# Quantised self- and cross-attention, GELU-gated feed-forward, and a further attention

A Trainium2 kernel in raw Bass, and a series of changes to it. Each change is traced through the code, then its result is given.

The first part handles 16 sequences in phases of eight groups, two heads per group; from the second phase to the last but one the kinds alternate between the two quantised attentions, and 13 rounds of two phases run in a loop. In a group's turn PE issues the scores one group ahead, transposes the probabilities of two groups back and multiplies by values three groups back. The projections and transposes of neighbouring sequences, called fills, go between these steps through the two PSUM banks `PJ`, and `ORDER` lists them so that waits on `pj_filled` and `pj_emptied` can be counted. ACT does exponentials and bank releases, DVE maxima, probabilities, quantising and residuals, Pool small scalings and bias sums, and SP the DMAs, all ordered by counted semaphores. The second part runs the feed-forward in two halves of eight chunks, the second half together with a further attention.

## The inputs

The reference program's inputs, by name, type and shape:

~~~text
x: float32 [16, 256, 512]
ctx_1024: float32 [16, 256, 512]
L0_xattn_ln1_g: float32 [512]
L0_xattn_ln1_b: float32 [512]
L0_xattn_ln2_g: float32 [512]
L0_xattn_ln2_b: float32 [512]
L0_xattn_ln3_g: float32 [512]
L0_xattn_ln3_b: float32 [512]
L0_xattn_a1_wq: float32 [512, 512]
L0_xattn_a1_wk: float32 [512, 512]
L0_xattn_a1_wv: float32 [512, 512]
L0_xattn_a1_wo: float32 [512, 512]
L0_xattn_a1_bo: float32 [512]
L0_xattn_a2_wq: float32 [512, 512]
L0_xattn_a2_wk: float32 [512, 512]
L0_xattn_a2_wv: float32 [512, 512]
L0_xattn_a2_wo: float32 [512, 512]
L0_xattn_a2_bo: float32 [512]
L0_xattn_ff_w1: float32 [512, 4096]
L0_xattn_ff_b1: float32 [4096]
L0_xattn_ff_w2: float32 [2048, 512]
L0_xattn_ff_b2: float32 [512]
L0_xattn_d_q1: float32 [1]
L0_xattn_d_k1: float32 [1]
L0_xattn_d_v1: float32 [1]
L0_xattn_d_w1: float32 [1]
L0_xattn_d_q2: float32 [1]
L0_xattn_d_k2: float32 [1]
L0_xattn_d_v2: float32 [1]
L0_xattn_d_w2: float32 [1]
L1_xattn_ln1_w: float32 [512]
L1_xattn_ln1_b: float32 [512]
L1_xattn_ln2_w: float32 [512]
L1_xattn_ln2_b: float32 [512]
L1_xattn_Wq: float32 [512, 512]
L1_xattn_bq: float32 [512]
L1_xattn_Wk: float32 [512, 512]
L1_xattn_bk: float32 [512]
L1_xattn_Wv: float32 [512, 512]
L1_xattn_bv: float32 [512]
~~~

## The kernel

This version passes the check below. Parts that the changes do not touch are left out, as marked.

~~~python
from contextlib import ExitStack
import concourse.bass as bass
from concourse import mybir
P = 128
ALU = mybir.AluOpType
ACT = mybir.ActivationFunctionType
F32 = mybir.dt.float32
BF16 = mybir.dt.bfloat16
F32R = mybir.dt.float32r
AX_X = mybir.AxisListType.X
B, TOK, D = 16, 256, 512
TT = TOK // P
KC = D // P
H0, DH0 = 16, 32
H1, DH1 = 8, 64
FF = 2048
FC = FF // P
GROUPS = H0 // 2
EPS = 1e-5
SCALE0 = DH0 ** -0.5
SCALE1 = DH1 ** -0.5
ROUND = 12582912.0
QMIN, QMAX, WMAX = -128.0, 127.0, 255.0
NAMES = ["x", "ctx_1024"] + ["L0_xattn_" + n for n in (
# ... lines 25 to 28 left out
def build(nc, t, out):
    ctx = ExitStack()
    def sb(stack, name, shape, dt=F32):
        return stack.enter_context(nc.sbuf_tensor(name, shape, dt))
    def ps(stack, name, shape, dt=F32):
        return stack.enter_context(nc.psum_tensor(name, shape, dt))
    def sem(name):
        return ctx.enter_context(nc.semaphore(name))
    with ctx:
# ... lines 38 to 40 left out
        mid = nc.dram_tensor("mid_dram", (B, P, TT, D), F32).ap()
# ... lines 42 to 81 left out
        N_CONSTS = 16 * (len(cols) + 1 + 4 + 8)
        def w_view(w):
            return w.rearrange("(k p) n -> p k n", p=P)
# ... lines 85 to 87 left out
        def ln_stats(dve, s, src, n):
            for j in range(TT):
                nc.vector.bn_stats(bn[:, j, :], src[:, j, :]).then_inc(s["bn_stats_done"], 1)
            dve.wait_ge(s["bn_stats_done"], TT * (n + 1))
            nc.vector.memset(spacer[:], 0.0)
            for j in range(TT):
                nc.vector.bn_aggr(mv[:, j, :], bn[:, j, :]).then_inc(s["moments_done"], 1)
        def ln_rstd(pool, s, n):
            pool.wait_ge(s["moments_done"], TT * (n + 1))
            nc.gpsimd.tensor_tensor(vare[:], mv[:, :, 1], eps[:], ALU.add).then_inc(s["vare_done"], 1)
            pool.wait_ge(s["vare_done"], n + 1)
            nc.gpsimd.tensor_tensor(rstd[:], vare[:], neghalf[:], ALU.pow).then_inc(s["rstd_done"], 1)
        def ln_xhat(dve, s, src, dst, n):
            dve.wait_ge(s["rstd_done"], n + 1)
            for j in range(TT):
                nc.vector.tensor_scalar(dst[:, j, :], src[:, j, :], mv[:, j, 0:1], rstd[:, j:j + 1],
                                        ALU.subtract, ALU.mult).then_inc(s["xhat_done"], 1)
# ... lines 105 to 145 left out
        def affine_dve(dst, bank, j, g, b, done):
            for c in range(2):
                k = 2 * j + c
                last = nc.vector.tensor_scalar(dst[:, k, :], bank[:, c * TOK:(c + 1) * TOK], g[:, k:k + 1],
                                               b[:, k:k + 1], ALU.mult, ALU.add)
            last.then_inc(done, 1)
        PHASE2_FILLS = {0: [("q1", 0)], 1: [("q1", 1)], 2: [("k1", 0)], 3: [("k1", 1)], 4: [("o1", 0)],
                        5: [("o1", 1)], 6: [("v1", 0)], 7: [("ctxT", 0), ("ctxT", 1), ("v1", 1)]}
        PHASE1_FILLS = {0: [("h2T", 0), ("h2T", 1), ("k2", 0)], 1: [("q2", 0)], 2: [("q2", 1)], 3: [("k2", 1)],
                        4: [("o2", 0)], 5: [("o2", 1)], 6: [("v2", 0)], 7: [("hT", 0), ("hT", 1), ("v2", 1)]}
        def without(fills, *names):
            return {g: [f for f in fs if f[0] not in names] for g, fs in fills.items()}
        def listed(*phases):
            return [f for fills in phases for g in range(GROUPS) for f in fills.get(g, [])]
        def both(*names):
            return [(n, j) for n in names for j in range(2)]
        FIRST_FILLS = without(PHASE1_FILLS, "o2")
        ORDER = {
            "first": both("hT@0", "q1@0", "k1@0", "v1@0", "ctxT", "o1", "hT@1", "q1@1", "k1@1", "v1@1")
            + listed(FIRST_FILLS),
            "loop": listed(PHASE2_FILLS, PHASE1_FILLS),
            "peeled": listed(PHASE2_FILLS, without(PHASE1_FILLS, "hT")),
            "last": listed({4: [("o1", 0)], 5: [("o1", 1)], 7: both("ctxT")}) + both("o2")
            + listed(without(PHASE1_FILLS, "hT", "o2")) + both("o2@15"),
        }
        ROUNDS = B - 3
        def bank_of(stage, name, j):
            return 1 - j if name == "q2" else j
        def fills_of(stage, bank):
# ... lines 175 to 184 left out
        QUANTISED = ("q1", "k1", "v1", "q2", "k2", "v2")
        def kind_of(name):
            return name.split("@")[0]
        def quantised_before(stage, b, name, j):
            def those(s):
                return [f for f in ORDER[s] if kind_of(f[0]) in QUANTISED]
            n = those(stage).index((name, j))
            if stage != "first":
                n += len(those("first")) + len(those("loop")) * (b if stage == "loop" else ROUNDS)
            if stage == "last":
                n += len(those("peeled"))
            return n
        class Phase:
            def __init__(self, a, n, stage, b, fills, q_at, v_at, o_fill=None):
                self.a, self.n, self.stage, self.b, self.fills = a, n, stage, b, fills
                self.q_at, self.v_at, self.o_fill = q_at, v_at, o_fill
            def group(self, g):
                return GROUPS * self.n + g
            def steps(self, g):
                return self.fills.get(g, [])
        def at(stage, b, name, j):
            return (stage, b, name, j)
        def phase2(stage, b, n, fills, o_stage=None):
            if stage == "loop":
                base = 18 + 12 * b
            elif stage == "peeled":
                base = 18 + 12 * ROUNDS
            else:
                base = 18 + 12 * (ROUNDS + 1) + (6 if b == B - 1 else 0)
            return Phase(1, n, stage, b, fills, (base - 4, base - 2), base,
                         (stage, b, "o2" if isinstance(b, int) and b == B - 1 else "o1", 1))
        def phase1(stage, b, n, fills):
            base = 18 + 12 * (b if stage == "loop" else ROUNDS)
            return Phase(0, n, stage, b, fills, (base + 3, base + 4), base + 6, (stage, b, "o2", 1))
        TURNED = ("hT", "h2T", "ctxT")
        def turned_before(stage, b, name, j, kinds=TURNED):
            def those(s, fills=None):
                return [f[0] for f in (ORDER[s] if fills is None else fills)
                        if f[1] == 0 and kind_of(f[0]) in TURNED]
            n = 0
            if stage != "first":
                n += len(those("first")) + len(those("loop")) * (b if stage == "loop" else ROUNDS)
            if stage == "last":
                n += len(those("peeled"))
            here = those(stage, ORDER[stage][:ORDER[stage].index((name, j))])
            while here and kind_of(here[-1]) not in kinds:
                here.pop()
            return n + len(here)
        WEIGHTS = ("a1_wq", "a1_wk", "a1_wv", "a2_wk", "a2_wq", "a2_wv")
        W_CHUNKS = len(WEIGHTS) * KC
        STAGES = 2 * TT
        FIRST_CHUNKS = 3 * KC
        P_A = Phase(0, 0, "first", 0, {7: both("ctxT")}, (3, 4), 6)
        P_B = Phase(0, 1, "first", -1, FIRST_FILLS, (9, 10), 12, ("first", 0, "o1", 1))
        P_Y = phase2("last", B - 2, 30, {4: [("o1", 0)], 5: [("o1", 1)], 7: both("ctxT")})
        P_Z = phase2("last", B - 1, 31, {})
        def round_phases(stage, b):
            two_ = phase2(stage, b, 2 * b + 2, PHASE2_FILLS)
            fills = PHASE1_FILLS if stage == "loop" else without(PHASE1_FILLS, "hT")
            one_ = phase1(stage, b, 2 * b + 3, fills)
            if stage == "loop":
# ... lines 246 to 249 left out
        with ExitStack() as one:
# ... lines 251 to 278 left out
            S = [ps(one, f"S{i}", [P, 2, 2, TOK]) for i in range(2)]
            T = ps(one, "T", [P, 2, TT, TOK], BF16)
            O = ps(one, "O", [P, 2, TOK])
            PJ = [ps(one, f"PJ{i}", [P, 512]) for i in range(2)]
# ... lines 283 to 326 left out
            def wait_emptied(eng, where):
                eng.wait_ge(pj_emptied[bank_of(where[0], *where[2:])], before(*where) + 1)
            def ln_x1(b):
                return 2 * b + 2 if not (isinstance(b, int) and b == B - 1) else 2 * b + 1
            def ln_x(b):
                return 2 * b - 1
            def wait_weight(pe, name):
                pe.wait_ge(w_low_done, KC * (WEIGHTS.index(name) + 1))
            def pe_fill(pe, where):
                stage, b, name, j = where
                kind = kind_of(name)
                bank = bank_of(stage, name, j)
                n = before(*where)
                if not (isinstance(n, int) and n == 0):
                    pe.wait_ge(pj_emptied[bank], n)
                if kind == "hT" or kind == "h2T":
                    seq = {"hT@0": 0, "hT@1": 1, "hT": b + 3, "h2T": b + 1}[name]
                    m = 0 if name == "hT@0" else (1 if name == "hT@1" else (ln_x(seq) if kind == "hT" else ln_x1(seq)))
                    pe.wait_ge(ln["xhat_done"], TT * (m + 1))
                    ins = transpose_chunks(PJ[bank], xhat, j)
                elif kind == "ctxT":
                    seq = 0 if stage == "first" else b + 1
                    pe.wait_ge(ctx_loaded, 16 * (seq + 1))
                    ins = transpose_chunks(PJ[bank], ctx_in, j)
                elif kind in ("o1", "o2"):
                    if stage == "first":
                        done = 1
                    elif name == "o2@15":
                        done = 32
                    elif stage == "last":
                        done = 30 if kind == "o1" else 31
                    else:
                        done = 2 * b + (2 if kind == "o1" else 3)
                    pe.wait_ge(oT_done, 2 * done)
                    if stage == "first":
                        pe.wait_ge(wo_loaded[0], 16)
                    ins = by_token(PJ[bank], wo[0 if kind == "o1" else 1], oT, j)
                else:
                    from_ctx = kind in ("k2", "v2")
                    pe.wait_ge(turned_low_done, 2 * turned_before(*where, ("ctxT",) if from_ctx else ("hT", "h2T")))
                    w = "a" + kind[1] + "_w" + kind[0]
                    if stage == "first":
                        wait_weight(pe, w)
                    ins = (by_token_split if kind[0] == "v" else by_channel_split)(
                        PJ[bank], w1[w], ctxT if from_ctx else hT, j)
                ins.then_inc(pj_filled[bank], 1)
            def pe_scores(pe, ph, g):
                pe.wait_ge(quantised, ph.q_at[g // (GROUPS // 2)])
                if not (isinstance(ph.n, int) and ph.n == 0 and g < 2):
                    pe.wait_ge(exp_done, 4 * (ph.group(g) - 1))
                for i in range(2):
                    h = 2 * g + i
                    r = DH0 * (h % 4)
                    for qt in range(TT):
                        ins = nc.tensor.matmul(S[g % 2][:, i, qt, :],
                                               qT[ph.a][r:r + DH0, h // 4, qt * P:(qt + 1) * P],
                                               kT[ph.a][r:r + DH0, h // 4, :], start=True, stop=True)
                ins.then_inc(scores_done, 1)
            def pe_transpose_probs(pe, ph, g):
                n = ph.group(g)
                pe.wait_ge(prob_quantised, n + 1)
                if not (isinstance(n, int) and n == 0):
                    pe.wait_ge(pT_done, n)
                for i in range(2):
                    for qt in range(TT):
                        for kc in range(TT):
                            ins = nc.tensor.transpose(T[:, i, kc, qt * P:(qt + 1) * P],
                                                      pq[:, g % 2, 2 * i + qt, kc * P:(kc + 1) * P], ident16[:])
                ins.then_inc(prob_transposed, 1)
            def pe_pv(pe, ph, g):
                pe.wait_ge(pT_done, ph.group(g) + 1)
                if g == 0:
                    pe.wait_ge(quantised, ph.v_at)
                if g % (GROUPS // 2) == 0 and not (isinstance(ph.n, int) and ph.n == 0 and g == 0):
                    pe.wait_ge(oT_done, 2 * ph.n + g // (GROUPS // 2))
                for i in range(2):
                    h = 2 * g + i
                    r = DH0 * (h % 4)
                    for kc in range(TT):
                        ins = nc.tensor.matmul(O[r:r + DH0, (h // 4) % 2, :],
                                               vQ[ph.a][:, kc, h * DH0:(h + 1) * DH0],
                                               pT[:, g % 2, i, kc, :], start=(kc == 0), stop=(kc == TT - 1))
                ins.then_inc(pv_done, 1)
            def pe_phase(pe, ph, prev, nxt):
                for g in range(GROUPS):
                    if g + 1 < GROUPS:
                        pe_scores(pe, ph, g + 1)
                    elif nxt:
                        pe_scores(pe, nxt, 0)
                    fills = ph.steps(g)
                    for name, j in fills:
                        if kind_of(name) in ("hT", "h2T", "ctxT"):
                            pe_fill(pe, at(ph.stage, ph.b, name, j))
                    if g >= 2:
                        pe_transpose_probs(pe, ph, g - 2)
                    elif prev:
                        pe_transpose_probs(pe, prev, g + GROUPS - 2)
                    if g >= 3:
                        pe_pv(pe, ph, g - 3)
                    elif prev:
                        pe_pv(pe, prev, g + GROUPS - 3)
                    for name, j in fills:
                        if kind_of(name) not in ("hT", "h2T", "ctxT"):
                            pe_fill(pe, at(ph.stage, ph.b, name, j))
            def pe_drain(pe, ph):
                for g in range(3):
                    if g < 2:
                        pe_transpose_probs(pe, ph, g + GROUPS - 2)
                    pe_pv(pe, ph, g + GROUPS - 3)
            def act_shift(act, where):
                stage, b, name, j = where
                bank = bank_of(stage, name, j)
# ... lines 439 to 471 left out
            def act_pT(act, ph, g):
                n = ph.group(g)
                act.wait_ge(prob_transposed, n + 1)
                if not (isinstance(n, int) and n < 2):
                    act.wait_ge(pv_done, n - 1)
                nc.scalar.copy(pT[:, g % 2], T[:]).then_inc(pT_done, 1)
            def act_oT(act, ph, half):
                act.wait_ge(pv_done, ph.group((half + 1) * GROUPS // 2))
                if half == 0 and ph.o_fill:
                    wait_filled(act, ph.o_fill)
                nc.scalar.activation(oT[:, 2 * half:2 * half + 2, :], O[:], ACT.Copy,
                                     scale=wv_scale[:, ph.a:ph.a + 1]).then_inc(oT_done, 1)
            def late(ph, prev, g):
                p, s = (ph, g - 1) if g else (prev, GROUPS - 1)
                if p is None:
                    return []
                return [at(p.stage, p.b, n, j) for n, j in p.steps(s) if kind_of(n) not in ("hT", "h2T", "ctxT")]
            def transposed(ph, g, j):
                return [at(ph.stage, ph.b, n, i) for n, i in ph.steps(g)
                        if kind_of(n) in ("hT", "h2T", "ctxT") and i == j]
            def act_phase(act, ph, prev):
                for g in range(GROUPS):
# ... lines 494 to 500 left out
                        act_oT(act, ph, 0)
                    if g == 3 and prev:
                        act_oT(act, prev, 1)
                    for where in transposed(ph, g, 0):
                        act_transposed(act, where)
                    act_exp(act, ph, g)
                    if g >= 2:
                        act_pT(act, ph, g - 2)
                    elif prev:
                        act_pT(act, prev, g + GROUPS - 2)
            def act_drain(act, ph):
                for where in late(None, ph, 0):
                    act_shift(act, where)
                for g in range(2):
                    act_pT(act, ph, g + GROUPS - 2)
                act_oT(act, ph, 1)
            def dve_quantise(dve, where):
                stage, b, name, j = where
                n = quantised_before(*where)
                bank = bank_of(stage, name, j)
                wait_emptied(dve, where)
                nc.vector.tensor_scalar(shifted[:, bank, :], shifted[:, bank, :], ROUND + QMAX, ROUND + QMIN,
                                        ALU.min, ALU.max).then_inc(clipped, 1)
                dst = DEST[kind_of(name)]
                dst = dst[:, j, :] if name[0] == "v" else dst[:, 2 * j:2 * j + 2, :].rearrange("p c n -> p (c n)")
                dve.wait_ge(clipped, n + 1)
                nc.vector.tensor_scalar(dst, shifted[:, bank, :], ROUND, None, ALU.subtract).then_inc(quantised, 1)
            def dve_transposed(dve, where):
                stage, b, name, j = where
                n = turned_before(stage, b, name, 0)
                wait_filled(dve, where)
                if kind_of(name) == "ctxT":
                    nc.vector.tensor_copy(turned[:, 2:4, :], PJ[1][:].rearrange("p (c n) -> p c n", c=2)).then_inc(
                        pj_emptied[1], 1)
                else:
                    i = "2" if kind_of(name) == "h2T" else "1"
                    affine_dve(turned, PJ[1], 1, cols[f"ln{i}_g"], cols[f"ln{i}_b"], pj_emptied[1])
                wait_emptied(dve, where)
                parts = parts_of(where)
                nc.vector.tensor_copy(parts[:, 0, 2:4, :], turned[:, 2:4, :]).then_inc(turned_high_done, 1)
                dve.wait_ge(turned_high_done, 2 * (n + 1))
                nc.vector.tensor_tensor(parts[:, 1, 2:4, :], turned[:, 2:4, :], parts[:, 0, 2:4, :],
                                        ALU.subtract).then_inc(turned_low_done, 1)
            def dve_max(dve, ph, g):
                dve.wait_ge(scores_done, ph.group(g) + 1)
                nc.vector.tensor_reduce(negmax[:, g % 2, :], S[g % 2][:].rearrange("p i q n -> p (i q) n"), AX_X,
                                        ALU.max, negate=True).then_inc(max_done, 1)
            def dve_probs(dve, ph, g):
                n = ph.group(g)
                s = g % 2
                dve.wait_ge(dsum_done, n + 1)
                nc.vector.reciprocal(rsum[:, s, :], dsum[:, s, :]).then_inc(rsum_done, 1)
                dve.wait_ge(rsum_done, n + 1)
                for i in range(4):
                    nc.vector.tensor_scalar(e[:, s, i, :], e[:, s, i, :], rsum[:, s, i:i + 1], WMAX, ALU.mult,
                                            ALU.min).then_inc(prob_scaled, 1)
                dve.wait_ge(prob_scaled, 4 * (n + 1))
                if not (isinstance(n, int) and n < 2):
                    dve.wait_ge(prob_transposed, n - 1)
                nc.vector.tensor_scalar(pq[:, s], e[:, s], ROUND, ROUND, ALU.add,
                                        ALU.subtract).then_inc(prob_quantised, 1)
            def dve_residual(dve, where):
                stage, b, name, j = where
                seq = {"first": 0, "last": B - 1 if name in ("o1", "o2@15") else B - 2}.get(
                    stage, b + 1 if name == "o1" else b)
                wait_filled(dve, where)
                if name == "o1":
                    if j == 0:
                        dve.wait_ge(x_bo_done, seq + 1)
                        if stage != "first":
                            dve.wait_ge(x1_bo_done, seq)
                    src, dst = x_bo, x1
                else:
                    if j == 0:
                        dve.wait_ge(x1_bo_done, seq + 1)
                    src, dst = x2, x2
                nc.vector.tensor_tensor(dst[:, j, :], PJ[j][:], src[:, j, :], ALU.add).then_inc(pj_emptied[j], 1)
            def dve_ln_x1(dve, stage, b, m):
                for j in range(TT):
                    wait_emptied(dve, (stage, b, "o1", j))
                ln_stats(dve, ln, x1, m)
            def dve_phase(dve, ph, prev, nxt):
                for g in range(GROUPS):
# ... lines 584 to 586 left out
                    if g + 1 < GROUPS:
                        dve_max(dve, ph, g + 1)
                    elif nxt:
                        dve_max(dve, nxt, 0)
                    for where in transposed(ph, g, 1):
                        dve_transposed(dve, where)
                    if g:
                        dve_probs(dve, ph, g - 1)
                    elif prev:
                        dve_probs(dve, prev, GROUPS - 1)
                    for where in late(ph, prev, g):
                        (dve_quantise if kind_of(where[2]) in QUANTISED else dve_residual)(dve, where)
                    if ("o1", 1) in ph.steps(5):
                        if g == 6:
                            dve_ln_x1(dve, ph.stage, ph.b, ln_x1(ph.b + 1))
                        if g == 7:
                            ln_xhat(dve, ln, x1, xhat, ln_x1(ph.b + 1))
                    if ("hT", 1) in ph.steps(7):
                        if g == 3:
                            dve.wait_ge(x_loaded, 16 * (ph.b + 4))
                            ln_stats(dve, ln, x_in, ln_x(ph.b + 3))
                        if g == 5:
                            ln_xhat(dve, ln, x_in, xhat, ln_x(ph.b + 3))
            def dve_drain(dve, ph):
                dve_probs(dve, ph, GROUPS - 1)
                for where in late(None, ph, 0):
                    dve_quantise(dve, where)
            def pool_bias(pool, ph, g):
                pool.wait_ge(max_done, ph.group(g) + 1)
                nc.gpsimd.tensor_tensor(bias[:, g % 2, :], negmax[:, g % 2, :], qk_scale4[:, ph.a, :],
                                        ALU.mult).then_inc(bias_done, 1)
            def pool_dsum(pool, ph, g):
                pool.wait_ge(exp_done, 4 * (ph.group(g) + 1))
                nc.gpsimd.tensor_tensor(dsum[:, g % 2, :], sums[:, g % 2, :], delta_w4[:, ph.a, :],
                                        ALU.mult).then_inc(dsum_done, 1)
            def pool_x_bo(pool, b):
                pool.wait_ge(x_loaded, 16 * (b + 1))
                for j in range(TT):
                    ins = nc.gpsimd.tensor_tensor(x_bo[:, j, :], x_in[:, j, :], rows["a1_bo"][:], ALU.add)
                ins.then_inc(x_bo_done, 1)
            def pool_x1_bo(pool, b):
                pool.wait_ge(x2_stored, 16 * b + 1)
                for j in range(TT):
                    ins = nc.gpsimd.tensor_tensor(x2[:, j, :], x1[:, j, :], rows["a2_bo"][:], ALU.add)
                ins.then_inc(x1_bo_done, 1)
            def pool_turned_low(pool, where):
                n = turned_before(*where)
                pool.wait_ge(turned_high_done, 2 * (n + 1))
                parts = parts_of(where)
                nc.gpsimd.tensor_tensor(parts[:, 1, 0:2, :], turned[:, 0:2, :], parts[:, 0, 0:2, :],
                                        ALU.subtract).then_inc(turned_low_done, 1)
            def pool_phase(pool, ph, nxt):
                for g in range(GROUPS):
                    if g + 1 < GROUPS:
                        pool_bias(pool, ph, g + 1)
                    elif nxt:
                        pool_bias(pool, nxt, 0)
                    for where in transposed(ph, g, 0):
                        pool_turned_low(pool, where)
                    if ph.a == 1 and g == 2 and ("o1", 1) in ph.steps(5):
                        pool_x1_bo(pool, ph.b)
                    pool_dsum(pool, ph, g)
                    if g == 6 and ("o1", 1) in ph.steps(5):
                        ln_rstd(pool, ln, ln_x1(ph.b + 1))
                        if ph.stage != "last":
                            for j in range(TT):
                                wait_emptied(pool, (ph.stage, ph.b, "o1", j))
                            pool_x_bo(pool, ph.b + 2)
                    if g == 3 and ("hT", 1) in ph.steps(7):
                        ln_rstd(pool, ln, ln_x(ph.b + 3))
            DELTA = {"q1": 0, "k1": 1, "v1": 2, "q2": 4, "k2": 5, "v2": 6}
            DEST = {"q1": qT[0], "k1": kT[0], "v1": vQ[0], "q2": qT[1], "k2": kT[1], "v2": vQ[1]}
            HEAVY0 = [("first", 0, n, j) for n in ("q1@0", "k1@0", "v1@0") for j in range(2)]
            HEAVY1 = [("first", 0, n, j) for n in ("q1@1", "k1@1", "v1@1") for j in range(2)]
            TAIL = [("last", B - 2, n, j) for g in range(GROUPS)
                    for n, j in without(PHASE1_FILLS, "hT", "o2").get(g, [])]
            with nc.Block() as block:
                @block.sync
                def _(sp):
# ... lines 666 to 676 left out
                    sp.dma_start(wo[1][:], w_view(t["a2_wo"])).then_inc(wo_loaded[1], 16)
                    sp.wait_ge(ln["xhat_done"], TT)
                    sp.wait_ge(x_bo_done, 1)
                    sp.dma_start(x_in[:], x_v[1]).then_inc(x_loaded, 16)
                    wait_filled(sp, ("first", 0, "ctxT", 1))
                    sp.dma_start(ctx_in[:], ctx_v[1]).then_inc(ctx_loaded, 16)
                    sp.wait_ge(ln["xhat_done"], 2 * TT)
                    sp.wait_ge(x_bo_done, 2)
                    sp.dma_start(x_in[:], x_v[2]).then_inc(x_loaded, 16)
                    def store(stage, b, name="o2"):
                        for j in range(TT):
                            wait_emptied(sp, (stage, b, name, j))
                        sp.dma_start(mid[B - 1 if name == "o2@15" else b], x2[:]).then_inc(x2_stored, 16)
                    with sp.Fori(0, ROUNDS) as b:
                        sp.wait_ge(x_bo_done, b + 3)
                        sp.dma_start(x_in[:], x_v[b + 3]).then_inc(x_loaded, 16)
                        wait_filled(sp, ("loop", b, "ctxT", 1))
                        sp.dma_start(ctx_in[:], ctx_v[b + 2]).then_inc(ctx_loaded, 16)
                        store("loop", b)
                    wait_filled(sp, ("peeled", ROUNDS, "ctxT", 1))
                    sp.dma_start(ctx_in[:], ctx_v[B - 1]).then_inc(ctx_loaded, 16)
                    store("peeled", ROUNDS)
# ... lines 699 to 702 left out
                def _(pool):
# ... lines 704 to 719 left out
                    for j in range(TT):
                        wait_emptied(pool, ("first", 0, "o1", j))
                    pool_x_bo(pool, 1)
                    pool_turned_low(pool, ("first", 0, "hT@1", 0))
# ... lines 724 to 875 left out
                        pe_fill(pe, ("last", B - 2, "o2@15", j))
        HC = FC // 2
        with ExitStack() as both_halves:
            w2 = {n: sb(both_halves, "w_" + n, [P, KC, D]) for n in ("Wq", "Wk", "Wv")}
            part = nc.dram_tensor("part_dram", (B, P, TT, D), F32).ap()
            late_w_loaded = sem("late_w_loaded")
            for half in range(2):
              attends = half == 1
              tag = "AB"[half]
              with ExitStack() as two:
                up = sb(two, "up" + tag, [P, HC, 2, KC, 2, P], F32R)
                down = sb(two, "down" + tag, [P, HC, 2, D], F32R)
                stage = sb(two, "stage" + tag, [P, 3, 1024])
                stage_up = stage[:, 0:2, :].rearrange("p s (g k n) -> p s g k n", g=2, k=KC)
                stage_down = stage[:, 2, :].rearrange("p (s d) -> p s d", s=2)
                e4 = stage[:, 0, :].rearrange("p (s t n) -> p s t n", s=2, t=TT)
# ... lines 892 to 914 left out
                AG = [ps(two, f"AG{i}{tag}", [P, 512]) for i in range(2)]
                Y = [ps(two, f"Y{i}{tag}", [P, 512]) for i in range(2)]
                XT = [ps(two, f"XT{i}{tag}", [P, 512]) for i in range(2)]
# ... lines 918 to 951 left out
                STATS_AT, TURN_AT = (4, None) if attends else (3, 6)
                BASE_UNIT = 16 if attends else 1
                FILLS = (0, 1, 2, 3) + (("k", "v", "q") if attends else ())
                def fill2(b, name):
                    return len(FILLS) * b + FILLS.index(name)
                LNS = ("cT", "h3T'", "h4T") if attends else ("h3T'",)
                def ln_no(b, name, last=False):
                    if name == "h3T":
                        return 0
                    return 1 + len(LNS) * b + LNS.index(name) - (1 if last and name == "h4T" else 0)
                def pe_turn(pe, b, name, j, last=False):
                    n = ln_no(b, name, last)
                    pe.wait_ge(xt_emptied[j], n)
                    pe.wait_ge(ln4["xhat_done"], TT * (n + 1))
                    transpose_chunks(XT[j], xhatB if name in ("h3T", "h3T'") else xhatA, j).then_inc(xt_filled[j], 1)
                def pe_project(pe, b, name, j, last=False):
                    pe.wait_ge(ag_emptied[j], fill2(b, name))
                    for i in range(2):
                        pe.wait_ge(xt_emptied[i], ln_no(b, "h4T" if name == "q" else "cT", last) + 1)
                    if name == "v":
                        ins = by_token(AG[j], w2["Wv"], cT, j)
# ... lines 973 to 975 left out
                def pe_up(pe, b, f):
# ... lines 977 to 984 left out
                    ins.then_inc(ag_filled[j], 1)
                def pe_down(pe, b, f):
                    pe.wait_ge(mid_low_done, HC * b + f + 1)
                    if f == 0:
                        pe.wait_ge(x3_done, TT * b)
                    for tt in range(TT):
                        ins = split_matmul(Y[tt][:], lambda l: mid_parts[:, f % 2, l, tt * P:(tt + 1) * P],
                                           lambda r: down[:, f, r, :], f == 0, f == HC - 1)
                    ins.then_inc(down_done, 1)
# ... lines 994 to 1005 left out
                def pe_transpose4(pe, b, h):
                    n = H1 * b + h
                    pe.wait_ge(exp4_done, TT * (n + 1))
                    if h >= 1:
                        pe.wait_ge(p4T_done, n)
                    for qt in range(TT):
                        for kc in range(TT):
                            ins = nc.tensor.transpose(T4[:, kc, qt * P:(qt + 1) * P],
                                                      e4[:, h % 2, qt, kc * P:(kc + 1) * P], ident[:])
                    ins.then_inc(probs4_transposed, 1)
                def pe_pv4(pe, b, h):
                    n = H1 * b + h
                    pe.wait_ge(p4T_done, n + 1)
                    for qt in range(TT):
                        for kc in range(TT):
                            ins = nc.tensor.matmul(O4[qt][:, h * DH1:(h + 1) * DH1],
                                                   p4T[:, h % 2, kc, qt * P:(qt + 1) * P],
                                                   v4[:, kc, h * DH1:(h + 1) * DH1], start=(kc == 0),
                                                   stop=(kc == TT - 1))
                    ins.then_inc(pv4_done, 1)
                def q_ready(b):
                    return fill2(b, "q") + 1
                def pe_sequence2(pe, b, attend=attends, last=False):
                    pe.wait_ge(h3_low_done, 2 * (b + 1))
                    for f in range(HC):
                        if f == TURN_AT and not attends and not last:
                            for j in range(2):
                                pe_turn(pe, b, "h3T'", j)
                        pe_up(pe, b, f)
                        if attend:
                            pe_scores4(pe, b - 1, f)
                            if f >= 1:
                                pe_transpose4(pe, b - 1, f - 1)
                        if f >= 1:
                            pe_down(pe, b, f - 1)
                        if attend and f >= 2:
                            pe_pv4(pe, b - 1, f - 2)
                    if attend:
                        pe_transpose4(pe, b - 1, H1 - 1)
                        pe_pv4(pe, b - 1, H1 - 2)
                    pe_down(pe, b, HC - 1)
                    if attend:
                        pe_pv4(pe, b - 1, H1 - 1)
                    if attends:
                        for j in range(2):
                            pe_turn(pe, b, "cT", j)
                        for j in range(2):
                            pe_project(pe, b, "k", j, last)
                        if not last:
                            for j in range(2):
                                pe_turn(pe, b, "h3T'", j)
                        pe_project(pe, b, "v", 0, last)
# ... lines 1058 to 1100 left out
                def act_gate(act, b, f):
                    act.wait_ge(ag_filled[f % 2], fill2(b, f // 2) + 1)
                    if f >= 2:
                        act.wait_ge(mid_done, HC * b + f - 1)
                    c = FC + half * HC + f
                    nc.scalar.activation(gate[:, f % 2, :], AG[f % 2][:, TOK:2 * TOK], ACT.Gelu,
                                         bias=ff_b1[:, c:c + 1]).then_inc(gate_done, 1)
                def act_exp4(act, b, h):
                    act.wait_ge(max4_done, H1 * b + h + 1)
                    for qt in range(TT):
                        nc.scalar.activation(e4[:, h % 2, qt, :], S4[:, qt, :], ACT.Exp,
                                             bias=negmax4[:, h % 2, qt:qt + 1],
                                             accum_out=sums4[:, qt, h:h + 1]).then_inc(exp4_done, 1)
                def act_p4T(act, b, h):
                    act.wait_ge(probs4_transposed, H1 * b + h + 1)
                    if h >= 2:
                        act.wait_ge(pv4_done, H1 * b + h - 1)
                    nc.scalar.copy(p4T[:, h % 2], T4).then_inc(p4T_done, 1)
                def act_sequence2(act, b, attend=attends, last=False):
                    for f in range(HC):
                        if isinstance(b, int) and b == 0 and f + 1 < HC:
# ... lines 1122 to 1148 left out
                def dve_post(dve, b, name, last=False):
                    if name in ("h3T", "cT", "h3T'", "h4T"):
                        dve.wait_ge(xt_filled[1], ln_no(b, name, last) + 1)
                        if name == "h3T'":
                            dve.wait_ge(h3_low_done, 2 * (b + 1))
                        dst, g, bb = affine_of(name)
                        affine_dve(dst, XT[1], 1, g, bb, xt_emptied[1])
                        return
                    dve.wait_ge(ag_filled[1], fill2(b, name) + 1)
                    if name == "v":
                        nc.vector.tensor_copy(v4[:, 1, :], AG[1][:]).then_inc(ag_emptied[1], 1)
                    else:
                        for c in range(2):
                            if name == "q":
                                ins = nc.vector.tensor_scalar(q4T[:, 2 + c, :], AG[1][:, c * TOK:(c + 1) * TOK],
                                                              cols["bq"][:, 2 + c:3 + c], SCALE1, ALU.add, ALU.mult)
                            else:
                                ins = nc.vector.tensor_scalar(k4T[:, 2 + c, :], AG[1][:, c * TOK:(c + 1) * TOK],
                                                              cols["bk"][:, 2 + c:3 + c], None, ALU.add)
                        ins.then_inc(ag_emptied[1], 1)
# ... lines 1169 to 1192 left out
                def dve_max4(dve, b, h):
                    dve.wait_ge(scores4_done, H1 * b + h + 1)
                    nc.vector.tensor_reduce(negmax4[:, h % 2, :], S4, AX_X, ALU.max, negate=True).then_inc(
                        max4_done, 1)
                def dve_result(dve, b):
                    dve.wait_ge(exp4_done, TT * H1 * (b + 1))
                    nc.vector.reciprocal(rsum4[:], sums4[:]).then_inc(rsum4_done, 1)
                    dve.wait_ge(rsum4_done, b + 1)
                    dve.wait_ge(pv4_done, H1 * (b + 1))
                    dve.wait_ge(stored, 16 * b + 1)
                    dve.wait_ge(x3_bv_done, b + 1)
# ... lines 1204 to 1212 left out
                def dve_x3(dve, b):
                    dve.wait_ge(down_done, HC * (b + 1))
                    dve.wait_ge(base_ready, BASE_UNIT * (b + 1))
                    if attends:
# ... lines 1217 to 1221 left out
                def dve_sequence2(dve, b, attend=attends, last=False):
# ... lines 1223 to 1236 left out
                            ln_stats(dve, ln4, y_in, ln_no(b, "h3T'"))
                        if f == STATS_AT + 1 and not last:
                            ln_xhat(dve, ln4, y_in, xhatB, ln_no(b, "h3T'"))
                        if f == TURN_AT and not attends and not last:
                            dve_post(dve, b, "h3T'")
                    if attends:
                        dve_x3(dve, b)
                        dve_post(dve, b, "cT", last)
                        dve.wait_ge(x3_done, TT * (b + 1))
                        ln_stats(dve, ln4, x3, ln_no(b, "h4T", last))
                        dve_post(dve, b, "k", last)
                        ln_xhat(dve, ln4, x3, xhatA, ln_no(b, "h4T", last))
                        if not last:
                            dve_post(dve, b, "h3T'")
# ... lines 1251 to 1270 left out
                def pool_mid_low(pool, b, f):
                    pool.wait_ge(mid_high_done, HC * b + f + 1)
                    nc.gpsimd.tensor_tensor(mid_parts[:, f % 2, 1, :], mid_act[:, f % 2, :],
                                            mid_parts[:, f % 2, 0, :], ALU.subtract).then_inc(mid_low_done, 1)
# ... lines 1275 to 1294 left out
                with nc.Block() as block:
                    @block.sync
                    def _(sp):
# ... lines 1298 to 1305 left out
                        def loads(b, b1, b2, normed):
# ... lines 1307 to 1311 left out
                            if attends:
                                sp.wait_ge(ln4["xhat_done"], TT * (ln_no(b, "cT") + 1))
                                load_kv(b1)
                                sp.wait_ge(x3_done, TT * (b + 1))
# ... lines 1316 to 1410 left out
                                if h < H1:
                                    pe_scores4(pe, B - 1, h)
                                if 1 <= h <= H1:
                                    pe_transpose4(pe, B - 1, h - 1)
                                if h >= 2:
                                    pe_pv4(pe, B - 1, h - 2)
def layout(inputs):
    import numpy as np
    a = {}
    for n, v in inputs.items():
        v = np.asarray(v)
        n = n.replace("L0_xattn_", "").replace("L1_xattn_", "p_")
        n = {"ctx_1024": "ctx", "p_Wq": "Wq", "p_Wk": "Wk", "p_Wv": "Wv", "p_bq": "bq", "p_bk": "bk",
# ... lines 1424 to 1430 left out
def kernel(**inputs):
# ... lines 1432 to 1437 left out
    for name, a in layout(inputs).items():
        arrays[f"in_{name}_dram"] = a
        t[name] = nc.dram_tensor(f"in_{name}_dram", a.shape, _mybir.dt.from_np(a.dtype), kind="ExternalInput").ap()
    out = nc.dram_tensor("out_dram", (B, TOK, D), F32, kind="ExternalOutput").ap()
# ... lines 1442 to 1445 left out
~~~

## The check

Each version is built for the chip and then run in the instruction-level simulator with its race detector on. The run must end, and the outputs must be finite and agree with the reference within bounds. A version can fail by a data race (a PSUM bank conflict among them), a semaphore race, a deadlock, NaN or inf, wrong values, a read of memory that it has not written, or a refusal by the build. The simulator fills memory that was never written with NaN and refuses most reads of bytes that still belong to an earlier tile.

## Change 1, to the kernel above

~~~diff
--- before.py
+++ after.py
@@ -149,10 +149,12 @@
                 last = nc.vector.tensor_scalar(dst[:, k, :], bank[:, c * TOK:(c + 1) * TOK], g[:, k:k + 1],
                                                b[:, k:k + 1], ALU.mult, ALU.add)
             last.then_inc(done, 1)
-        PHASE2_FILLS = {0: [("q1", 0)], 1: [("q1", 1)], 2: [("k1", 0)], 3: [("k1", 1)], 4: [("o1", 0)],
-                        5: [("o1", 1)], 6: [("v1", 0)], 7: [("ctxT", 0), ("ctxT", 1), ("v1", 1)]}
+        PHASE2_FILLS = {0: [("q1", 0)], 1: [("q1", 1)], 2: [("k1", 0)], 3: [("k1", 1)],
+                         4: [("ctxT", 0), ("ctxT", 1), ("o1", 0)], 5: [("o1", 1)], 6: [("v1", 0)], 7: [("v1", 1)]}
         PHASE1_FILLS = {0: [("h2T", 0), ("h2T", 1), ("k2", 0)], 1: [("q2", 0)], 2: [("q2", 1)], 3: [("k2", 1)],
-                        4: [("o2", 0)], 5: [("o2", 1)], 6: [("v2", 0)], 7: [("hT", 0), ("hT", 1), ("v2", 1)]}
+                         4: [("o2", 0)], 5: [("o2", 1)], 6: [("v2", 0)], 7: [("hT", 0), ("hT", 1), ("v2", 1)]}
+        CTX_AT, HT_AT = 4, 7
+        STATS_X_AT, XHAT_X_AT = 3, 5
         def without(fills, *names):
             return {g: [f for f in fs if f[0] not in names] for g, fs in fills.items()}
         def listed(*phases):
@@ -165,7 +167,7 @@
             + listed(FIRST_FILLS),
             "loop": listed(PHASE2_FILLS, PHASE1_FILLS),
             "peeled": listed(PHASE2_FILLS, without(PHASE1_FILLS, "hT")),
-            "last": listed({4: [("o1", 0)], 5: [("o1", 1)], 7: both("ctxT")}) + both("o2")
+            "last": listed(without(PHASE2_FILLS, "q1", "k1", "v1")) + both("o2")
             + listed(without(PHASE1_FILLS, "hT", "o2")) + both("o2@15"),
         }
         ROUNDS = B - 3
@@ -234,9 +236,9 @@
         W_CHUNKS = len(WEIGHTS) * KC
         STAGES = 2 * TT
         FIRST_CHUNKS = 3 * KC
-        P_A = Phase(0, 0, "first", 0, {7: both("ctxT")}, (3, 4), 6)
+        P_A = Phase(0, 0, "first", 0, {CTX_AT: both("ctxT")}, (3, 4), 6)
         P_B = Phase(0, 1, "first", -1, FIRST_FILLS, (9, 10), 12, ("first", 0, "o1", 1))
-        P_Y = phase2("last", B - 2, 30, {4: [("o1", 0)], 5: [("o1", 1)], 7: both("ctxT")})
+        P_Y = phase2("last", B - 2, 30, without(PHASE2_FILLS, "q1", "k1", "v1"))
         P_Z = phase2("last", B - 1, 31, {})
         def round_phases(stage, b):
             two_ = phase2(stage, b, 2 * b + 2, PHASE2_FILLS)
@@ -601,11 +603,11 @@
                             dve_ln_x1(dve, ph.stage, ph.b, ln_x1(ph.b + 1))
                         if g == 7:
                             ln_xhat(dve, ln, x1, xhat, ln_x1(ph.b + 1))
-                    if ("hT", 1) in ph.steps(7):
-                        if g == 3:
+                    if ("hT", 1) in ph.steps(HT_AT):
+                        if g == STATS_X_AT:
                             dve.wait_ge(x_loaded, 16 * (ph.b + 4))
                             ln_stats(dve, ln, x_in, ln_x(ph.b + 3))
-                        if g == 5:
+                        if g == XHAT_X_AT:
                             ln_xhat(dve, ln, x_in, xhat, ln_x(ph.b + 3))
             def dve_drain(dve, ph):
                 dve_probs(dve, ph, GROUPS - 1)
@@ -652,7 +654,7 @@
                             for j in range(TT):
                                 wait_emptied(pool, (ph.stage, ph.b, "o1", j))
                             pool_x_bo(pool, ph.b + 2)
-                    if g == 3 and ("hT", 1) in ph.steps(7):
+                    if g == STATS_X_AT and ("hT", 1) in ph.steps(HT_AT):
                         ln_rstd(pool, ln, ln_x(ph.b + 3))
             DELTA = {"q1": 0, "k1": 1, "v1": 2, "q2": 4, "k2": 5, "v2": 6}
             DEST = {"q1": qT[0], "k1": kT[0], "v1": vQ[0], "q2": qT[1], "k2": kT[1], "v2": vQ[1]}
~~~

The change moves the `ctxT` fills from group 7 to group 4 of each phase that makes them, rebuilds the "last" order from `PHASE2_FILLS`, and names some group numbers as constants. Two things are to be checked: whether `ORDER` still lists fills in the sequence in which each engine fills and empties the `PJ` banks, and whether `ctx_in` and `ctxT` are overwritten only after their last reads.

`listed` walks groups 0 to 7 and keeps each list's order, so phase 2 now gives k1 1, ctxT 0, ctxT 1, o1 0, o1 1. `pe_phase` issues a group's turned kinds first and the others after `pe_pv`, so group 4 reaches PE as ctxT 0, ctxT 1, o1 0, the listed sequence. `P_Y` and `ORDER["last"]` both take `without(PHASE2_FILLS, "q1", "k1", "v1")`, and `P_A` holds ctxT alone. The quantised kinds keep their order, so `q_at` and `v_at` still fit. Counts taken from `ORDER` match the banks.

`ctx_in` is read by the two ctxT fills. SP reloads it after `wait_filled(sp, ("loop", b, "ctxT", 1))`; the Trainium skill's page "TensorE: Matmul & The Clock Gate" says matmuls complete in program order, so both reads are over. Round b's load is number b + 3, which the next ctxT awaits as `16 * (seq + 1)`.

The old `ctxT` is last read by v2 1, in group 7 of the phase before. The new contents come from fills that stand behind it on PE, and `dve_transposed` opens with `wait_filled(dve, where)`. No part is rewritten under a reader.

Verdict: it passes the check.

Result: the version passed the check.

## Change 2, on top of change 1

This one passes the check and is taken as given; later changes start from it.

~~~diff
--- before.py
+++ after.py
@@ -150,9 +150,9 @@
                                                b[:, k:k + 1], ALU.mult, ALU.add)
             last.then_inc(done, 1)
         PHASE2_FILLS = {0: [("q1", 0)], 1: [("q1", 1)], 2: [("k1", 0)], 3: [("k1", 1)],
-                         4: [("ctxT", 0), ("ctxT", 1), ("o1", 0)], 5: [("o1", 1)], 6: [("v1", 0)], 7: [("v1", 1)]}
+                        4: [("ctxT", 0), ("ctxT", 1), ("o1", 0)], 5: [("o1", 1)], 6: [("v1", 0)], 7: [("v1", 1)]}
         PHASE1_FILLS = {0: [("h2T", 0), ("h2T", 1), ("k2", 0)], 1: [("q2", 0)], 2: [("q2", 1)], 3: [("k2", 1)],
-                         4: [("o2", 0)], 5: [("o2", 1)], 6: [("v2", 0)], 7: [("hT", 0), ("hT", 1), ("v2", 1)]}
+                        4: [("o2", 0)], 5: [("o2", 1)], 6: [("v2", 0)], 7: [("hT", 0), ("hT", 1), ("v2", 1)]}
         CTX_AT, HT_AT = 4, 7
         STATS_X_AT, XHAT_X_AT = 3, 5
         def without(fills, *names):
@@ -416,13 +416,13 @@
                     elif nxt:
                         pe_scores(pe, nxt, 0)
                     fills = ph.steps(g)
-                    for name, j in fills:
-                        if kind_of(name) in ("hT", "h2T", "ctxT"):
-                            pe_fill(pe, at(ph.stage, ph.b, name, j))
                     if g >= 2:
                         pe_transpose_probs(pe, ph, g - 2)
                     elif prev:
                         pe_transpose_probs(pe, prev, g + GROUPS - 2)
+                    for name, j in fills:
+                        if kind_of(name) in ("hT", "h2T", "ctxT"):
+                            pe_fill(pe, at(ph.stage, ph.b, name, j))
                     if g >= 3:
                         pe_pv(pe, ph, g - 3)
                     elif prev:
@@ -516,17 +516,23 @@
                 for g in range(2):
                     act_pT(act, ph, g + GROUPS - 2)
                 act_oT(act, ph, 1)
-            def dve_quantise(dve, where):
+            def dve_clip(dve, where):
                 stage, b, name, j = where
-                n = quantised_before(*where)
                 bank = bank_of(stage, name, j)
                 wait_emptied(dve, where)
                 nc.vector.tensor_scalar(shifted[:, bank, :], shifted[:, bank, :], ROUND + QMAX, ROUND + QMIN,
                                         ALU.min, ALU.max).then_inc(clipped, 1)
+            def dve_unshift(dve, where):
+                stage, b, name, j = where
+                n = quantised_before(*where)
+                bank = bank_of(stage, name, j)
                 dst = DEST[kind_of(name)]
                 dst = dst[:, j, :] if name[0] == "v" else dst[:, 2 * j:2 * j + 2, :].rearrange("p c n -> p (c n)")
                 dve.wait_ge(clipped, n + 1)
                 nc.vector.tensor_scalar(dst, shifted[:, bank, :], ROUND, None, ALU.subtract).then_inc(quantised, 1)
+            def dve_quantise(dve, where):
+                dve_clip(dve, where)
+                dve_unshift(dve, where)
             def dve_transposed(dve, where):
                 stage, b, name, j = where
                 n = turned_before(stage, b, name, 0)
@@ -547,7 +553,7 @@
                 dve.wait_ge(scores_done, ph.group(g) + 1)
                 nc.vector.tensor_reduce(negmax[:, g % 2, :], S[g % 2][:].rearrange("p i q n -> p (i q) n"), AX_X,
                                         ALU.max, negate=True).then_inc(max_done, 1)
-            def dve_probs(dve, ph, g):
+            def dve_probs(dve, ph, g, fills=()):
                 n = ph.group(g)
                 s = g % 2
                 dve.wait_ge(dsum_done, n + 1)
@@ -881,10 +887,7 @@
             w2 = {n: sb(both_halves, "w_" + n, [P, KC, D]) for n in ("Wq", "Wk", "Wv")}
             part = nc.dram_tensor("part_dram", (B, P, TT, D), F32).ap()
             late_w_loaded = sem("late_w_loaded")
-            for half in range(2):
-              attends = half == 1
-              tag = "AB"[half]
-              with ExitStack() as two:
+            def feed_forward_half(half, attends, tag, two):
                 up = sb(two, "up" + tag, [P, HC, 2, KC, 2, P], F32R)
                 down = sb(two, "down" + tag, [P, HC, 2, D], F32R)
                 stage = sb(two, "stage" + tag, [P, 3, 1024])
@@ -1038,19 +1041,22 @@
                             pe_scores4(pe, b - 1, f)
                             if f >= 1:
                                 pe_transpose4(pe, b - 1, f - 1)
-                        if f >= 1:
-                            pe_down(pe, b, f - 1)
+                        if f >= 2:
+                            pe_down(pe, b, f - 2)
                         if attend and f >= 2:
                             pe_pv4(pe, b - 1, f - 2)
                     if attend:
+                        pe_pv4(pe, b - 1, H1 - 2)
+                    pe_down(pe, b, HC - 2)
+                    if attend:
                         pe_transpose4(pe, b - 1, H1 - 1)
-                        pe_pv4(pe, b - 1, H1 - 2)
+                    if attends:
+                        pe_turn(pe, b, "cT", 0)
+                        if attend:
+                            pe_pv4(pe, b - 1, H1 - 1)
+                        pe_turn(pe, b, "cT", 1)
                     pe_down(pe, b, HC - 1)
-                    if attend:
-                        pe_pv4(pe, b - 1, H1 - 1)
                     if attends:
-                        for j in range(2):
-                            pe_turn(pe, b, "cT", j)
                         for j in range(2):
                             pe_project(pe, b, "k", j, last)
                         if not last:
@@ -1242,8 +1248,8 @@
                         if f == TURN_AT and not attends and not last:
                             dve_post(dve, b, "h3T'")
                     if attends:
+                        dve_post(dve, b, "cT", last)
                         dve_x3(dve, b)
-                        dve_post(dve, b, "cT", last)
                         dve.wait_ge(x3_done, TT * (b + 1))
                         ln_stats(dve, ln4, x3, ln_no(b, "h4T", last))
                         dve_post(dve, b, "k", last)
@@ -1416,6 +1422,9 @@
                                     pe_transpose4(pe, B - 1, h - 1)
                                 if h >= 2:
                                     pe_pv4(pe, B - 1, h - 2)
+            for half in range(2):
+                with ExitStack() as two:
+                    feed_forward_half(half, half == 1, "AB"[half], two)
 def layout(inputs):
     import numpy as np
     a = {}
~~~

## Change 3, on top of change 2

~~~diff
--- before.py
+++ after.py
@@ -416,13 +416,13 @@
                     elif nxt:
                         pe_scores(pe, nxt, 0)
                     fills = ph.steps(g)
+                    for name, j in fills:
+                        if kind_of(name) in ("hT", "h2T", "ctxT"):
+                            pe_fill(pe, at(ph.stage, ph.b, name, j))
                     if g >= 2:
                         pe_transpose_probs(pe, ph, g - 2)
                     elif prev:
                         pe_transpose_probs(pe, prev, g + GROUPS - 2)
-                    for name, j in fills:
-                        if kind_of(name) in ("hT", "h2T", "ctxT"):
-                            pe_fill(pe, at(ph.stage, ph.b, name, j))
                     if g >= 3:
                         pe_pv(pe, ph, g - 3)
                     elif prev:
@@ -506,6 +506,9 @@
                     for where in transposed(ph, g, 0):
                         act_transposed(act, where)
                     act_exp(act, ph, g)
+                    for where in late(ph, prev, g):
+                        if kind_of(where[2]) in QUANTISED:
+                            act_shift(act, where)
                     if g >= 2:
                         act_pT(act, ph, g - 2)
                     elif prev:
@@ -558,10 +561,14 @@
                 s = g % 2
                 dve.wait_ge(dsum_done, n + 1)
                 nc.vector.reciprocal(rsum[:, s, :], dsum[:, s, :]).then_inc(rsum_done, 1)
+                for where in fills:
+                    dve_clip(dve, where)
                 dve.wait_ge(rsum_done, n + 1)
                 for i in range(4):
                     nc.vector.tensor_scalar(e[:, s, i, :], e[:, s, i, :], rsum[:, s, i:i + 1], WMAX, ALU.mult,
                                             ALU.min).then_inc(prob_scaled, 1)
+                for where in fills:
+                    dve_unshift(dve, where)
                 dve.wait_ge(prob_scaled, 4 * (n + 1))
                 if not (isinstance(n, int) and n < 2):
                     dve.wait_ge(prob_transposed, n - 1)
@@ -598,12 +605,14 @@
                         dve_max(dve, nxt, 0)
                     for where in transposed(ph, g, 1):
                         dve_transposed(dve, where)
+                    fills = [f for f in late(ph, prev, g) if kind_of(f[2]) in QUANTISED]
                     if g:
-                        dve_probs(dve, ph, g - 1)
+                        dve_probs(dve, ph, g - 1, fills)
                     elif prev:
-                        dve_probs(dve, prev, GROUPS - 1)
+                        dve_probs(dve, prev, GROUPS - 1, fills)
                     for where in late(ph, prev, g):
-                        (dve_quantise if kind_of(where[2]) in QUANTISED else dve_residual)(dve, where)
+                        if kind_of(where[2]) not in QUANTISED:
+                            dve_residual(dve, where)
                     if ("o1", 1) in ph.steps(5):
                         if g == 6:
                             dve_ln_x1(dve, ph.stage, ph.b, ln_x1(ph.b + 1))
~~~

The change restores the turned fills' place before `pe_transpose_probs`, adds an `act_shift` loop after `act_exp`, and runs `dve_clip` and `dve_unshift` inside `dve_probs`. Two things are to be checked: whether every wait inside `dve_probs` can be met by work that does not depend on that same call, and whether `act_shift` runs exactly once per quantised fill, so that `pj_emptied` matches its waits.

In DVE turn g `dve_probs` serves group g - 1. `dsum_done` comes from Pool, `rsum_done`, `clipped` and `prob_scaled` from DVE instructions ahead of their waits, `prob_transposed` from PE turn g - 1, and `pj_emptied` from the shift of a fill issued in PE turn g - 1. The call's `prob_quantised` is first awaited in PE turn g + 1, so no wait depends on its own call.

In the version it starts from, `dve_quantise` needs every fill shifted once already to pass `wait_emptied(dve, where)`. The diff adds `act_shift(act, where)` and removes none, so two calls share each `where` of the new loop. The first such fill is `("k2", 0)` of group 0 in `P_B`, late at g = 1, bank 0. Both calls write `shifted[:, 0, :]`. Equal arguments give equal waits, which the first call has already met. `act_exp` serves group 1, whose scores PE issued before this fill. Nothing orders the second write after the first: a data race on `shifted`.

On a chip, the first release also lets PE refill `PJ[0]` while ACT reads it, a collision by the Trainium skill's page "PSUM — Partial Sum Buffer". The doubled `pj_emptied[0]` misleads later waits; the write comes before that increment.

Verdict: it fails with a data race.

Result: the version failed with a data race.

~~~text
RaceCondition: Single-core race (core 0)
WRITE(shifted) without proper synchronization with prior op WRITE(shifted) which is Activation instruction #94, but this WRITE is only synchronized with Activation instructions through #88.
Prior Instruction I-2270 : ACT Activation wait:S[quantised]>=11 out=[dt.float32@shifted_set:[[1024, 128], [1, 512]]] in=[dt.float32@PJ0_set:[[512, 128], [1, 512]], dt.float32@round_col_set:[[1, 128], [1, 1]], dt.float32@inv_set+5:[[8, 128], [1, 1]], 0] func=ActivationFunctionType.Identity  update:S[pj_emptied0]++1
[cut]
~~~

## Change 4, on top of change 2

~~~diff
--- before.py
+++ after.py
@@ -416,13 +416,13 @@
                     elif nxt:
                         pe_scores(pe, nxt, 0)
                     fills = ph.steps(g)
+                    for name, j in fills:
+                        if kind_of(name) in ("hT", "h2T", "ctxT"):
+                            pe_fill(pe, at(ph.stage, ph.b, name, j))
                     if g >= 2:
                         pe_transpose_probs(pe, ph, g - 2)
                     elif prev:
                         pe_transpose_probs(pe, prev, g + GROUPS - 2)
-                    for name, j in fills:
-                        if kind_of(name) in ("hT", "h2T", "ctxT"):
-                            pe_fill(pe, at(ph.stage, ph.b, name, j))
                     if g >= 3:
                         pe_pv(pe, ph, g - 3)
                     elif prev:
@@ -558,10 +558,14 @@
                 s = g % 2
                 dve.wait_ge(dsum_done, n + 1)
                 nc.vector.reciprocal(rsum[:, s, :], dsum[:, s, :]).then_inc(rsum_done, 1)
+                for where in fills:
+                    dve_clip(dve, where)
                 dve.wait_ge(rsum_done, n + 1)
                 for i in range(4):
                     nc.vector.tensor_scalar(e[:, s, i, :], e[:, s, i, :], rsum[:, s, i:i + 1], WMAX, ALU.mult,
                                             ALU.min).then_inc(prob_scaled, 1)
+                for where in fills:
+                    dve_unshift(dve, where)
                 dve.wait_ge(prob_scaled, 4 * (n + 1))
                 if not (isinstance(n, int) and n < 2):
                     dve.wait_ge(prob_transposed, n - 1)
@@ -598,12 +602,14 @@
                         dve_max(dve, nxt, 0)
                     for where in transposed(ph, g, 1):
                         dve_transposed(dve, where)
+                    fills = [f for f in late(ph, prev, g) if kind_of(f[2]) in QUANTISED]
                     if g:
-                        dve_probs(dve, ph, g - 1)
+                        dve_probs(dve, ph, g - 1, fills)
                     elif prev:
-                        dve_probs(dve, prev, GROUPS - 1)
+                        dve_probs(dve, prev, GROUPS - 1, fills)
                     for where in late(ph, prev, g):
-                        (dve_quantise if kind_of(where[2]) in QUANTISED else dve_residual)(dve, where)
+                        if kind_of(where[2]) not in QUANTISED:
+                            dve_residual(dve, where)
                     if ("o1", 1) in ph.steps(5):
                         if g == 6:
                             dve_ln_x1(dve, ph.stage, ph.b, ln_x1(ph.b + 1))
@@ -627,16 +633,18 @@
                 pool.wait_ge(exp_done, 4 * (ph.group(g) + 1))
                 nc.gpsimd.tensor_tensor(dsum[:, g % 2, :], sums[:, g % 2, :], delta_w4[:, ph.a, :],
                                         ALU.mult).then_inc(dsum_done, 1)
-            def pool_x_bo(pool, b):
+            def pool_x_bo(pool, b, tiles=range(TT)):
                 pool.wait_ge(x_loaded, 16 * (b + 1))
-                for j in range(TT):
+                for j in tiles:
                     ins = nc.gpsimd.tensor_tensor(x_bo[:, j, :], x_in[:, j, :], rows["a1_bo"][:], ALU.add)
-                ins.then_inc(x_bo_done, 1)
-            def pool_x1_bo(pool, b):
+                    if j == TT - 1:
+                        ins.then_inc(x_bo_done, 1)
+            def pool_x1_bo(pool, b, tiles=range(TT)):
                 pool.wait_ge(x2_stored, 16 * b + 1)
-                for j in range(TT):
+                for j in tiles:
                     ins = nc.gpsimd.tensor_tensor(x2[:, j, :], x1[:, j, :], rows["a2_bo"][:], ALU.add)
-                ins.then_inc(x1_bo_done, 1)
+                    if j == TT - 1:
+                        ins.then_inc(x1_bo_done, 1)
             def pool_turned_low(pool, where):
                 n = turned_before(*where)
                 pool.wait_ge(turned_high_done, 2 * (n + 1))
@@ -651,15 +659,17 @@
                         pool_bias(pool, nxt, 0)
                     for where in transposed(ph, g, 0):
                         pool_turned_low(pool, where)
-                    if ph.a == 1 and g == 2 and ("o1", 1) in ph.steps(5):
-                        pool_x1_bo(pool, ph.b)
                     pool_dsum(pool, ph, g)
-                    if g == 6 and ("o1", 1) in ph.steps(5):
-                        ln_rstd(pool, ln, ln_x1(ph.b + 1))
-                        if ph.stage != "last":
-                            for j in range(TT):
-                                wait_emptied(pool, (ph.stage, ph.b, "o1", j))
-                            pool_x_bo(pool, ph.b + 2)
+                    if ("o1", 1) in ph.steps(5):
+                        if g in (2, 3):
+                            pool_x1_bo(pool, ph.b, [g - 2])
+                        if g == 6:
+                            ln_rstd(pool, ln, ln_x1(ph.b + 1))
+                            if ph.stage != "last":
+                                for j in range(TT):
+                                    wait_emptied(pool, (ph.stage, ph.b, "o1", j))
+                        if g in (6, 7) and ph.stage != "last":
+                            pool_x_bo(pool, ph.b + 2, [g - 6])
                     if g == STATS_X_AT and ("hT", 1) in ph.steps(HT_AT):
                         ln_rstd(pool, ln, ln_x(ph.b + 3))
             DELTA = {"q1": 0, "k1": 1, "v1": 2, "q2": 4, "k2": 5, "v2": 6}
~~~

The change restores the turned fills' place before `pe_transpose_probs`, runs `dve_clip` and `dve_unshift` inside `dve_probs`, and spreads `pool_x1_bo` and `pool_x_bo` over two groups each. Two things are to be checked: whether `x1_bo_done` and `x_bo_done` rise once per sequence, after both tiles, before any dependent overwrite, and whether the `pj_emptied` wait inside `dve_probs` can always be met.

`("o1", 1) in ph.steps(5)` holds only for phases with phase-2 fills, where `a` is 1. Group 2 runs `pool_x1_bo` on tile 0 and group 3 on tile 1; only `j == TT - 1`, tile 1, increments. By the Trainium skill's "GPSIMD Engine Reference" a core finishes its share of one instruction before the next, so tile 1's completion covers tile 0. `dve_residual` overwrites `x1` in DVE turn 5 behind `dve.wait_ge(x1_bo_done, seq)` with seq = b + 1, the count after call b. `pool_x_bo` runs tile 0 in group 6, after both `wait_emptied`, and tile 1 in group 7. SP reloads `x_in` at `x_bo_done` b + 3, after calls 0 to b + 2.

In DVE turn g, `dve_clip` waits for the shift of a fill that PE issued in turn g - 1; `dve_quantise` made that wait in the same turn. What newly stands behind it is `prob_quantised` for group g - 1. Its first reader is `pe_transpose_probs` in PE turn g + 1; PE and `act_pT` in turn g need no probabilities later than group g - 2's. The shift needs nothing from this call, so its wait is met.

Verdict: it passes the check.

Result: the version passed the check.
